# A change to a kernel

A Trainium2 kernel in raw Bass. Each change is traced through the code before it is run; then its result is given, and at the end why.

## The inputs

From the reference program:

~~~python
kernel_name = 'mk_seq_postln_d1_jaxref_r4_1a40e1'
_drawn_inputs = setup_inputs
def setup_inputs(seed: int=0):
    np.random.seed(seed)
    _w = jnp.asarray
    def _L0_attn_setup():
        import jax, jax.numpy as jnp
        import numpy as np
        import math
        B, N, E, D = (4, 2048, 256, 64)
        key = jax.random.key(seed)
        kx, kq, kk, kv, ko = jax.random.split(key, 5)
        x = jax.random.normal(kx, (B, N, E), dtype=jnp.float32)
        wq = jnp.sign(jax.random.normal(kq, (D, E), dtype=jnp.float32)) / math.sqrt(E)
        wk = jnp.sign(jax.random.normal(kk, (D, E), dtype=jnp.float32)) / math.sqrt(E)
        wv = jnp.sign(jax.random.normal(kv, (D, E), dtype=jnp.float32)) / math.sqrt(E)
        wo = jnp.sign(jax.random.normal(ko, (E, D), dtype=jnp.float32)) / math.sqrt(D)
        return {'x': x, 'wq': wq, 'wk': wk, 'wv': wv, 'wo': wo}
    _L0_attn_in = _L0_attn_setup()
    def _L0_ffn_setup():
        import jax, jax.numpy as jnp
        import numpy as np
        D_IN, D_HID = (256, 1024)
        def _ternary(key, shape):
            return jax.random.randint(key, shape, -1, 2).astype(jnp.float32)
        def _tlin(x, w, s):
            return jnp.einsum('bsi,oi->bso', x, w) * s
        key = jax.random.key(seed)
        ks = jax.random.split(key, 12)
        inv = lambda fan: 1.0 / np.sqrt(fan).astype(np.float32)
        return {'x': jax.random.normal(ks[0], (4, 512, D_IN), dtype=jnp.float32), 'w1_w': _ternary(ks[1], (D_HID, D_IN)), 'w1_s': jax.random.uniform(ks[2], (D_HID,), dtype=jnp.float32) * inv(D_IN), 'w2_w': _ternary(ks[3], (D_HID, D_IN)), 'w2_s': jax.random.uniform(ks[4], (D_HID,), dtype=jnp.float32) * inv(D_IN), 'h1_w': _ternary(ks[5], (D_HID, D_HID)), 'h1_s': jax.random.uniform(ks[6], (D_HID,), dtype=jnp.float32) * inv(D_HID), 'h2_w': _ternary(ks[7], (D_HID, D_HID)), 'h2_s': jax.random.uniform(ks[8], (D_HID,), dtype=jnp.float32) * inv(D_HID), 'w3_w': _ternary(ks[9], (D_IN, D_HID)), 'w3_s': jax.random.uniform(ks[10], (D_IN,), dtype=jnp.float32) * inv(D_HID)}
    _L0_ffn_in = _L0_ffn_setup()
    _d = {'L0_attn_x': _L0_attn_in['x'], 'L0_attn_wq': _L0_attn_in['wq'], 'L0_attn_wk': _L0_attn_in['wk'], 'L0_attn_wv': _L0_attn_in['wv'], 'L0_attn_wo': _L0_attn_in['wo'], 'L0_ffn_w1_w': _L0_ffn_in['w1_w'], 'L0_ffn_w1_s': _L0_ffn_in['w1_s'], 'L0_ffn_w2_w': _L0_ffn_in['w2_w'], 'L0_ffn_w2_s': _L0_ffn_in['w2_s'], 'L0_ffn_h1_w': _L0_ffn_in['h1_w'], 'L0_ffn_h1_s': _L0_ffn_in['h1_s'], 'L0_ffn_h2_w': _L0_ffn_in['h2_w'], 'L0_ffn_h2_s': _L0_ffn_in['h2_s'], 'L0_ffn_w3_w': _L0_ffn_in['w3_w'], 'L0_ffn_w3_s': _L0_ffn_in['w3_s']}
    _x0 = _d['L0_attn_x']
    _d['L0_attn_x'] = jax.random.normal(jax.random.fold_in(jax.random.key(seed), 1), (1, 4096, 256), dtype=_x0.dtype)
    del _x0
    return _d
def setup_inputs(seed=0):
    import zlib
    import numpy as np
    out = dict(_drawn_inputs(seed))
    spreads = {}
    factors = {'L0_ffn_w1_w': 8.0,
     'L0_ffn_w1_s': 8.0,
     'L0_ffn_w2_w': 8.0,
     'L0_ffn_w2_s': 8.0,
     'L0_ffn_h1_w': 8.0,
     'L0_ffn_h1_s': 8.0,
     'L0_ffn_h2_w': 8.0,
     'L0_ffn_h2_s': 8.0,
     'L0_ffn_w3_w': 8.0,
     'L0_ffn_w3_s': 8.0}
    for name, (base, spread) in spreads.items():
        noise = np.random.default_rng([zlib.crc32(name.encode()), seed]).standard_normal(out[name].shape)
        drawn = base * np.exp(spread * noise) if base else spread * noise
        out[name] = jnp.asarray(drawn.astype(out[name].dtype))
    for name, factor in factors.items():
        out[name] = (out[name] * factor).astype(out[name].dtype)
    return out
~~~

## The kernel

This version passes the check below. Parts that the changes do not touch are left out, as marked.

~~~python
import math
import concourse.bass as bass
from concourse import mybir
from contextlib import ExitStack
P = 128
TOK, E, D, HID = 4096, 256, 64, 1024
BLK = 512
NB = TOK // BLK
NP = NB // 2
TPB = BLK // P
EC = E // P
HC = HID // P
# ... lines 13 to 15 left out
CTX_SCALE = math.sqrt(3.0 / D)
NCST = 2
WCH = 1024
W1_AT, W2_AT = 0, EC * HID
NPROD = 7
USES = 18
SLOTS = 3
NU = 2 * KH
BITS = 3 * KH
BIT_ORDER = [("wkv", 0), ("wq", 0), ("whole", 0), ("w12", 0), ("w12", 1), ("whole", 1), ("whole", 2), ("sums", 0), ("whole", 3),
             ("sums", 1), ("whole", 4), ("sums", 2), ("sums", 3), ("whole", 5), ("sums", 4),
             ("whole", 6), ("whole", 7), ("sums", 5), ("sums", 6), ("sums", 7), ("w3", 0), ("w3", 1)]
def n_bits(what, i):
    upto = BIT_ORDER.index((what, i)) + 1
    return sum(2 if kind == "sums" else 1 for kind, _ in BIT_ORDER[:upto])
# ... lines 31 to 39 stand in the diff
    return (0, 1, 2, 3, 4, 5) if p % 2 == 0 else (1, 0, 3, 2, 5, 4)
def homes(p, l):
    a, b, c, d, e, f = quarters(p)
    return (a, b, c, d, e, f) if l == 0 else (f, e, b, a, c, d)
def slot_of(p, u):
    return (u - 2 if p == NP - 1 and u >= 16 else u) % SLOTS
# ... lines 46 to 51 left out
def build(nc, xT_in, xr_in, wkv_src, wq_in, wo_in, w1_in, w2_in, h1_in, h2_in, w3_src, sc_in, s3_in, out):
# ... lines 53 to 55 left out
    with ctx:
        def sem(name):
            return ctx.enter_context(nc.semaphore(name))
# ... lines 59 to 70 left out
        w3 = sb("w3", [P, HC, E], f32r)
# ... lines 72 to 77 left out
        R = [sb(f"R{i}", [P, 2, KH, BLK], f32r) for i in range(SLOTS)]
        xr_at = top[0]
        xr = sb("xr", [P, 4, TPB * E])
        x1T_at = top[0]
        x1T = [sb(f"x1T{i}", [P, 2, EC, BLK], f32r) for i in range(2)]
        qs = [sb(f"qs{i}", [P, BLK], f32r) for i in range(2)]
# ... lines 84 to 86 left out
        T1s = sb("T1s", [2 * D, 2, E], f32r)
        beside5_at = top[0]
        s3b = sb("s3b", [P, E])
        sb("beside5_rest", [P, BLK - E])
        sc = sb("sc", [P, 4, HC])
        ident = sb("ident", [P, P])
        ones = sb("ones", [P, 1])
        nhalf = sb("nhalf", [P, TPB])
        eps = sb("eps", [P, TPB])
        nones = sb("nones", [P, TPB])
        shift = sb("shift", [P, 2, TPB])
        st = [sb(f"st{i}", [P, 2, TPB, 6]) for i in range(2)]
        mv = [sb(f"mv{i}", [P, 2, TPB, 2]) for i in range(2)]
        ve = [sb(f"ve{i}", [P, 2, TPB]) for i in range(2)]
        rstd = [sb(f"rstd{i}", [P, 2, TPB]) for i in range(2)]
# ... lines 102 to 124 left out
        ps = ctx.enter_context(nc.psum_tensor("ps", [P, 8, BLK], f32))
        A, B = 0, 4
# ... lines 127 to 132 left out
        xT_here = [sem(f"xT_in{f}") for f in range(NB)]
        q_raw, q_stored = sem("q_raw"), sem("q_stored")
        wq_rounded, xhi_done, xlo_done = sem("wq_rounded"), sem("xhi_done"), sem("xlo_done")
        xf_in = [sem(f"xf_in{i}") for i in range(4)]
# ... lines 137 to 151 left out
        q_ready, qhi_done, qlo_done = sem("q_ready"), sem("qhi_done"), sem("qlo_done")
        op_tile, op_ready, tr_ready = sem("op_tile"), sem("op_ready"), sem("tr_ready")
# ... lines 154 to 166 left out
        last_norm = [sem(f"last_norm{i}") for i in range(2)]
        tile_scaled = sem("tile_scaled")
        tile_sum = [sem(f"tile_sum{i}") for i in range(2)]
        tile_stats = [sem(f"tile_stats{i}") for i in range(2)]
        tile_aggr = [sem(f"tile_aggr{i}") for i in range(2)]
        tile_ve = [sem(f"tile_ve{i}") for i in range(2)]
        tile_rstd = [sem(f"tile_rstd{i}") for i in range(2)]
# ... lines 174 to 192 left out
        def xf_rows(b):
            return 16 if b < 4 else 48
        UNIT_STORED = 32
        def rows_bank(b):
            if b < NB - 2:
                return A + 2 * (b % 2)
            return B + 2 * (b % 2)
# ... lines 200 to 205 stand in the diff
            return x.rearrange("p (t c n) -> p c t n", c=EC, t=TPB)
# ... lines 207 to 213 stand in the diff
        def _(sp):
            sources = (h1_in, h2_in)
            def load_xT(f):
                sp.dma_start(xT[f][:, :], xT_in[:, f * TPB * E:(f + 1) * TPB * E]).then_inc(xT_here[f], 16)
            def store_q(b):
                sp.wait_ge(q_raw, b - 1)
                sp.dma_start(q_dram[:, b - 4, :], q_stage[b - 4][:, :]).then_inc(q_stored, 16)
            def load_q(b):
                sp.wait_ge(q_stored, 16 * (NB - 4))
                sp.dma_start(xr[:, b % 4, 0:BLK], q_dram[:, b - 4, :]).then_inc(xf_in[b % 4], 16)
            def load_rows(b):
                sp.dma_start(xr[:, b % 4, :], xr_in[:, b * TPB * E:(b + 1) * TPB * E]).then_inc(xf_in[b % 4], 16)
            def load_rows_late(b):
                sp.wait_ge(qlo_done, b + 1)
# ... lines 228 to 260 left out
            def store_block(b):
                if b == NB - 2:
# ... lines 263 to 265 left out
                sp.dma_start(out[:, b * TPB * E:(b + 1) * TPB * E], xr[:, b % 4, :]).then_inc(stored[b % 2], 16)
            sp.dma_start(xT[0][:, 0:E], xT_in[:, 0:E]).then_inc(x_first, 16)
            sp.dma_start(xT[0][:, E:TPB * E], xT_in[:, E:TPB * E]).then_inc(xT_here[0], 16)
            load_xT(1)
            for f in range(2, NB):
# ... lines 271 to 324 left out
            for p in range(1, NP):
# ... lines 326 to 338 left out
                if p < NP - 1:
                    for b in (2 * p + 2, 2 * p + 3):
                        sp.wait_ge(qlo_done, b + 1)
# ... lines 342 to 344 left out
            store_block(NB - 2)
            for q in range(TPB):
                sp.wait_ge(*((tile_norm[1], q + 1) if q < TPB - 1 else (last_norm[1], 1)))
                at = (NB - 1) * TPB * E + q * E
                sp.dma_start(out[:, at:at + E], xr[:, 3, q * E:(q + 1) * E]).then_inc(stored[1], 16)
# ... lines 350 to 352 left out
        def _(pool):
            nc.gpsimd.memset(ident[:, :], 0.0).then_inc(made, 1)
            pool.wait_ge(made, 1)
            nc.gpsimd.affine_select(out=ident[:, :], in_=ident[:, :], compare_op=ALU.not_equal, fill=1.0, base=0,
                                    pattern=[[-1, P]], channel_multiplier=1).then_inc(made, 1)
            nc.gpsimd.memset(ones[:, :], 1.0).then_inc(made, 1)
            nc.gpsimd.memset(nhalf[:, :], -0.5).then_inc(made, 1)
            nc.gpsimd.memset(eps[:, :], EPS).then_inc(made, 1)
# ... lines 361 to 363 left out
            def combine_first(i):
                w11, w21, _, w22 = (unit[i][:, a, :] for a in range(4))
                pool.wait_ge(unit_in[i], 16)
                pool.wait_ge(bits_done, n_bits("whole", i))
                if i >= 6:
                    pool.wait_ge(h_made, 2 * HC)
                nc.gpsimd.tensor_tensor(beside[i][:, :], w11, w21, ALU.subtract).then_inc(combo_step, 1)
                pool.wait_ge(combo_step, 3 * i + 1)
                nc.gpsimd.tensor_tensor(w21, w21, w22, ALU.add).then_inc(combo_step, 1)
            def combine_second(i):
                w11, w21, w12_, _ = (unit[i][:, a, :] for a in range(4))
                pool.wait_ge(combo_step, 3 * i + 2)
                nc.gpsimd.tensor_tensor(w11, w21, w11, ALU.subtract).then_inc(combo_step, 1)
                pool.wait_ge(combo_step, 3 * i + 3)
                nc.gpsimd.tensor_tensor(w12_, w12_, w11, ALU.subtract).then_inc(combos_made, 1)
            def combine(i):
                combine_first(i)
                combine_second(i)
            def inverse_deviation(ln, n):
                k = (n - ln) % 2
                pool.wait_ge(aggr_done[ln], n)
                nc.gpsimd.tensor_tensor(ve[ln][:, k, :], mv[ln][:, k, :, 1], eps[:, :], ALU.add).then_inc(ve_done[ln], 1)
                pool.wait_ge(ve_done[ln], n)
                nc.gpsimd.tensor_tensor(rstd[ln][:, k, :], ve[ln][:, k, :], nhalf[:, :], ALU.pow).then_inc(rstd_done[ln], 1)
            def lo_of_last(c):
# ... lines 389 to 391 left out
                nc.gpsimd.tensor_tensor(r[:, 1, c, :], quarter[operand_home(p, u)][:, c, :], r[:, 0, c, :].bitcast(f32),
                                        ALU.subtract).then_inc(lo_tail, 1)
            def shift_of_block():
                pool.wait_ge(tile_norm[0], ACT_TILES[0])
                nc.gpsimd.tensor_tensor(shift[:, 0, :], mv[1][:, 0, :, 0], nones[:, :], ALU.mult).then_inc(shift_half, 1)
                pool.wait_ge(shift_half, 1)
                pool.wait_ge(rstd_done[1], NB - 1)
                nc.gpsimd.tensor_tensor(shift[:, 0, :], shift[:, 0, :], rstd[1][:, 0, :], ALU.mult).then_inc(shift_done, 1)
            def shift_of_tile(ln, q):
                pool.wait_ge(tile_rstd[ln], q + 1)
# ... lines 402 to 414 stand in the diff
                else:
                    pool.wait_ge(gelu_done, n_gelu(2 * p, (0, 1, 3, 2)[which], c))
            def differences(p, l):
                L = 2 * p + l
                x11, _, x12, x22, t2 = (quarter[i] for i in homes(p, l)[:5])
                for c in range(KH):
                    quarter_made(p, l, 0, c)
                    quarter_made(p, l, 2, c)
                    nc.gpsimd.tensor_tensor(x12[:, c, :], x12[:, c, :], x11[:, c, :], ALU.subtract).then_inc(t_done, 1)
# ... lines 424 to 427 left out
                    elif p > 0:
# ... lines 429 to 432 left out
                    nc.gpsimd.tensor_tensor(t2[:, c, :], x22[:, c, :], x12[:, c, :], ALU.subtract).then_inc(t_done, 1)
            def further_differences(p, l):
                L, u0 = 2 * p + l, NPROD * l
                x11, x21, _, _, t2 = (quarter[i] for i in homes(p, l)[:5])
                for c in range(KH):
                    pool.wait_ge(lo_done, n_split(p, u0, c))
                    pool.wait_ge(t_done, n_t(L, 2 * c + 1))
                    nc.gpsimd.tensor_tensor(x11[:, c, :], t2[:, c, :], x11[:, c, :], ALU.subtract).then_inc(t_done, 1)
                for c in range(KH):
                    pool.wait_ge(lo_done, n_split(p, u0 + 1, c))
                    nc.gpsimd.tensor_tensor(x21[:, c, :], x21[:, c, :], t2[:, c, :], ALU.subtract).then_inc(t_done, 1)
            combine(0)
            inverse_deviation_tilewise(0)
            combine(1)
            combine_first(2)
            inverse_deviation(0, 1)
            pool.wait_ge(norm_done[0], 1)
            combine_second(2)
            combine(3)
            combine(4)
            for p in range(NP):
                differences(p, 0)
                if p > 0:
                    inverse_deviation(1, 2 * p)
                further_differences(p, 0)
                if p == 0:
                    for i in range(KH + 1, NU):
                        combine(i)
# ... lines 461 to 472 left out
        def _(act):
# ... lines 474 to 483 left out
            def copy_kvt(f):
                act.wait_ge(kvt_ready, f - 1)
                nc.scalar.copy(kvT[f % 2][:, :], ps[:, KV_BANK[f], :]).then_inc(kvt_out, 1)
# ... lines 487 to 498 left out
            def bits_of_whole(i):
                act.wait_ge(unit_in[i], 16)
                bits(unit[i][:, 0:3:2, :].bitcast(u16).rearrange("p a (n two) -> p a n two", two=2)[:, :, :, 0], 1 + i // KH, i % KH)
# ... lines 502 to 510 left out
            def raw_q(b):
                act.wait_ge(q_ready, b + 1)
                nc.scalar.copy(xr[:, b, 0:BLK] if b < 4 else q_stage[b - 4][:, :], ps[:, Q_BANK[b], :]).then_inc(q_raw, 1)
            def hi_of_q(b):
                if b < 2:
                    act.wait_ge(q_ready, b + 1)
                elif b == 2:
                    act.wait_ge(op_tile, TPB)
                else:
                    act.wait_ge(op_ready, max(b - 2, 1))
                if b in (2, 3):
                    act.wait_ge(q_raw, b - 1)
                elif b >= 4:
                    act.wait_ge(xf_in[b % 4], Q_HERE)
                nc.scalar.copy(qs[b % 2][:, :], ps[:, Q_BANK[b], :] if b < 2 else xr[:, b % 4, 0:BLK]).then_inc(qhi_done, 1)
            def hi_of_transposed(b, bank):
                act.wait_ge(tr_ready, b + 1)
                if b in (2, 3):
                    act.wait_ge(unit_out[b + 4], UNIT_STORED)
                for c in range(EC):
                    nc.scalar.copy(x1T[b % 2][:, 0, c, :], ps[:, bank + c, :]).then_inc(trhi_done, 1)
# ... lines 532 to 538 stand in the diff
                    act.wait_ge(h_made, HC * beta + j - 1)
                if beta == 2 and j == 0:
                    act.wait_ge(unit_out[6], UNIT_STORED)
                    act.wait_ge(unit_out[7], UNIT_STORED)
                nc.scalar.activation(sg[:, j % 2, :], ps[:, base + (2 * j) % 4, :], ACT.Silu, scale=sc[:, 0, j:j + 1]).then_inc(silu_done, 1)
            def slot_free(p, u):
# ... lines 545 to 552 left out
                elif u < 2 * NPROD:
                    act.wait_ge(prod, n_prod(2 * p + u // NPROD, u % NPROD, KH - 1))
                elif u < 16:
                    act.wait_ge(w3a, p + 1)
                elif u == 16:
# ... lines 558 to 560 left out
            def hi(p, u, c):
# ... lines 562 to 564 left out
                elif n in (2, 3, 4, 5):
                    act.wait_ge(t_done, n_t(L, t_of(n, c)))
                elif u < NPROD:
# ... lines 568 to 575 left out
            def copy_out(L, i, j):
# ... lines 577 to 579 left out
                elif L > 0:
# ... lines 581 to 588 left out
                nc.scalar.copy(U[:, 1 if i == 2 else 0, j, :], ps[:, B + j, :]).then_inc(cp_done, 1)
            def gelu(p, l, i, j):
# ... lines 591 to 593 left out
                if i == 0:
# ... lines 595 to 598 left out
                    elif p > 0:
# ... lines 600 to 616 left out
                nc.scalar.activation(quarter[dst][:, j, :], src, ACT.Gelu, scale=sc[:, 2 + l, chunk:chunk + 1]).then_inc(gelu_done, 1)
            def hidden(p, l):
# ... lines 619 to 639 left out
                for j in range(KH):
                    copy_out(L, 2, j)
                    hi(p, u0 + 5, j)
                    if L == 0 and j == 1:
                        bits_of_whole(7)
                if more:
                    for i in range(2):
# ... lines 647 to 650 left out
                        else:
                            hi_of_transposed(2 * p + 2 + i, A + 2 * i)
# ... lines 653 to 670 left out
                for j in range(KH):
# ... lines 672 to 674 left out
                    elif not more:
# ... lines 676 to 679 left out
            nc.scalar.activation(rstd[1][:, 0, 0:1], ones[:, :], ACT.Silu)
# ... lines 681 to 697 left out
            raw_q(3)
            for f in range(5, NB):
                copy_kvt(f)
            bits_of_whole(0)
            raw_q(4)
            act.wait_ge(t1_ready, 1)
            nc.scalar.activation(T1s[:, 0, :], ps[:, 3, 0:E], ACT.Copy, scale=CTX_SCALE).then_inc(t1_hi, 1)
            for i in range(2):
                bits_of_w12(i)
            bits_of_whole(1)
            for q in range(ACT_TILES[0]):
                normalise_tile(0, 0, q, q + 1, tile_norm[0])
            raw_q(5)
            raw_q(6)
            hi_of_transposed(0, 6)
            raw_q(7)
            act.wait_ge(cst_in, 16 * NCST)
            for j in range(HC):
                silu(0, j, A)
                if j == 0:
                    bits_of_whole(2)
                if 2 <= j <= 3:
                    bits_of_sums(0, range(j - 2, j - 1))
                if j == TR1_AFTER:
                    hi_of_transposed(1, 6)
                if j >= KH:
                    hi(0, 0, j - KH)
                if j == 5:
                    bits_of_whole(3)
            for j in range(HC):
                silu(1, j, A)
                if j <= 1:
                    bits_of_sums(1, range(j, j + 1))
                if j == 2:
                    bits_of_whole(4)
# ... lines 733 to 735 left out
            nc.scalar.activation(rstd[1][:, 0, 0:1], ones[:, :], ACT.Gelu)
            for p in range(NP):
                hidden(p, 0)
                hidden(p, 1)
                if p < NP - 1:
                    beta = 2 * p + 2
                    for j in range(HC):
                        silu(beta, j, B)
                        hi(p, 15 + j // KH, j % KH)
                    for j in range(HC):
                        silu(beta + 1, j, B)
# ... lines 747 to 752 left out
            for q in range(TPB):
                normalise_tile(1, NB - 2, q, ACT_TILES[0] + 1, tail_norm)
            for q in range(TPB - 1):
                normalise_tile(1, NB - 1, q, ACT_TILES[0] + q + 2, tile_norm[1])
        @block.vector
        def _(dve):
            def flag_out(s):
                dve.wait_ge(flagsum, s + 1)
                nc.vector.tensor_reduce(fsum[:, s:s + 1], flag_at(s), AX.X, ALU.max).then_inc(fsum_done, 1)
                dve.wait_ge(fsum_done, s + 1)
                nc.vector.tensor_scalar(flag[:, s:s + 1], fsum[:, s:s + 1], 0.0, None, ALU.is_gt).then_inc(flag_done, 1)
            def lo_of_q(b):
                lower = slice(D, 2 * D)
                raw = ps[lower, Q_BANK[b], :] if b < 2 else xr[lower, b % 4, 0:BLK]
                dve.wait_ge(qhi_done, b + 1)
                nc.vector.tensor_tensor(qs[b % 2][lower, :], raw, qs[b % 2][lower, :].bitcast(f32), ALU.subtract).then_inc(qlo_done, 1)
            def low_x(f):
# ... lines 770 to 772 left out
                nc.vector.tensor_tensor(tiles_of(xlo[f]), tiles_of(xT[f]), xhi[f % 4].bitcast(f32).rearrange("p c (t n) -> p c t n", t=TPB),
                                        ALU.subtract).then_inc(xlo_done, 1)
            def lo_of_transposed(b, bank):
                for c in range(EC):
                    dve.wait_ge(trhi_done, b * EC + (c + 1))
                    nc.vector.tensor_tensor(x1T[b % 2][:, 1, c, :], ps[:, bank + c, :], x1T[b % 2][:, 0, c, :].bitcast(f32),
                                            ALU.subtract).then_inc(trlo_done, 1)
            def residual1(b, bank):
                dve.wait_ge(op_ready, b)
                dve.wait_ge(xf_in[b % 4], xf_rows(b))
                nc.vector.tensor_tensor(xr[:, b % 4, :], ps[:, bank:bank + 2, :].rearrange("p a n -> p (a n)"),
                                        xr[:, b % 4, :], ALU.add).then_inc(sum_done[0], 1)
            def residual2(b):
# ... lines 786 to 791 left out
                nc.vector.tensor_tensor(scaled, rows_of(b), s3b[:, :].unsqueeze(1).broadcast_to([P, TPB, E]),
                                        ALU.mult).then_inc(w3_used, 1)
                dve.wait_ge(w3_used, b + 1)
                nc.vector.tensor_tensor(xr[:, b % 4, :], scaled.rearrange("p t e -> p (t e)"), xr[:, b % 4, :],
                                        ALU.add).then_inc(sum_done[1], 1)
            def stats(ln, b, n, tiles=range(TPB)):
                y = xr[:, b % 4, :].rearrange("p (t e) -> p t e", e=E)
                dve.wait_ge(sum_done[ln], n)
                if n > 2:
                    dve.wait_ge(norm_done[ln], n - 2)
                elif b == 2:
                    dve.wait_ge(tile_norm[0], ACT_TILES[0])
                    dve.wait_ge(last_norm[0], TPB - ACT_TILES[0])
                for q in tiles:
                    last = nc.vector.bn_stats(st[ln][:, b % 2, q, :], y[:, q, :])
                if tiles[-1] < TPB - 1:
                    return
                last.then_inc(stats_done[ln], 1)
                dve.wait_ge(stats_done[ln], n)
                for q in range(TPB):
                    last = nc.vector.bn_aggr(mv[ln][:, b % 2, q, :], st[ln][:, b % 2, q, :])
                last.then_inc(aggr_done[ln], 1)
            def normalise(ln, b, n):
                y = xr[:, b % 4, :].rearrange("p (t e) -> p t e", e=E)
                dve.wait_ge(rstd_done[ln], n)
                for q in range(TPB):
                    last = nc.vector.tensor_scalar(y[:, q, :], y[:, q, :], mv[ln][:, b % 2, q, 0:1], rstd[ln][:, b % 2, q:q + 1],
                                                   ALU.subtract, ALU.mult)
                last.then_inc(norm_done[ln], 1)
            def gate(p, beta, j, base):
# ... lines 822 to 825 left out
                nc.vector.scalar_tensor_tensor(quarter[dst][:, j % KH, :], ps[:, base + (2 * j + 1) % 4, :], sc[:, 1, j:j + 1],
                                               sg[:, j % 2, :], ALU.mult, ALU.mult).then_inc(h_made, 1)
            def lo(p, u, c):
                r = R[slot_of(p, u)]
                dve.wait_ge(hi_done, n_split(p, u, c))
                nc.vector.tensor_tensor(r[:, 1, c, :], quarter[operand_home(p, u)][:, c, :], r[:, 0, c, :].bitcast(f32),
                                        ALU.subtract).then_inc(lo_done, 1)
# ... lines 833 to 838 left out
            def add_first(L, j):
                dve.wait_ge(cp_done, n_copy(L, 0, j))
                dve.wait_ge(prod, n_prod(L, 1, j))
                nc.vector.tensor_tensor(U[:, 0, j, :], ps[:, A + j, :], U[:, 0, j, :], ALU.add).then_inc(add_done, 1)
            def add_fourth(L, j):
                dve.wait_ge(cp_done, n_copy(L, 2, j))
                dve.wait_ge(prod, n_prod(L, 5, j))
                nc.vector.tensor_tensor(U[:, 1, j, :], ps[:, A + j, :], U[:, 1, j, :], ALU.add).then_inc(add_done, 1)
            def add_third(L, j):
                dve.wait_ge(cp_done, n_copy(L, 1, j))
                dve.wait_ge(prod, n_prod(L, 6, j))
                nc.vector.tensor_tensor(U[:, 0, j, :], ps[:, A + j, :], U[:, 0, j, :], ALU.add).then_inc(add_done, 1)
            def hidden(p, l):
# ... lines 852 to 880 left out
                if more:
                    for i in range(2):
# ... lines 883 to 886 left out
                        else:
                            lo_of_transposed(a + i, A + 2 * i)
                for j in range(KH):
                    lo(p, u0 + 6, j)
                if L == 0:
                    flag_out(4)
                for j in range(KH + 1):
                    if j < KH:
                        add_fourth(L, j)
                    if L == 0 and j == KH - 1:
                        residual1(a, B)
                    if j > 0:
                        lo(p, u0 + 7, j - 1)
                if L == 0:
                    residual1(b, B + 2)
                if l == 0 and p > 0 and more:
                    residual1(a, B)
                    residual1(b, B + 2)
                if p == 0 and l == 1:
                    flag_out(6)
# ... lines 907 to 909 left out
                if l == 1 and not more:
                    residual2(NB - 2)
# ... lines 912 to 917 left out
                else:
                    for j in range(KH):
                        add_third(L, j)
                        if j < 2:
                            stats(1, NB - 2, NB - 1, (range(2), range(2, TPB))[j])
# ... lines 923 to 930 left out
            for f in range(NB):
# ... lines 932 to 934 left out
                nc.vector.tensor_copy(kv[f % 2][:, :], ps[:, KV_BANK[f], :]).then_inc(kv_out, 1)
                if f == 0:
                    low_x(0)
                    flag_out(0)
                elif f == 1:
# ... lines 940 to 944 left out
                elif f <= 4:
                    if f == 4:
                        lo_of_q(1)
                    low_x(f + 3)
            dve.wait_ge(et_ready, NB)
            nc.vector.tensor_copy(ET[:, :, :], ps[0:D, 2, 0:D].unsqueeze(1).broadcast_to([D, 2, D])).then_inc(et_out, 1)
            dve.wait_ge(t1_ready, 1)
# ... lines 952 to 981 stand in the diff
            for j in range(HC):
                gate(0, 0, j, A)
                if j == 0:
                    stats(0, 1, 1)
                if j == 2:
# ... lines 987 to 991 left out
            for j in range(HC):
                if j == KH:
                    dve.wait_ge(q_stored, 16 * (NB - 4))
                gate(0, 1, j, A)
                if j == 0:
                    lo(0, 0, KH - 1)
                if j == 5:
                    flag_out(2)
                if j % 2 == 1:
                    both_parts(j // 2)
            for p in range(NP):
                hidden(p, 0)
                hidden(p, 1)
                if p < NP - 1:
                    beta = 2 * p + 2
                    for j in range(HC):
                        gate(p + 1, beta, j, B)
# ... lines 1009 to 1012 left out
                    for j in range(HC):
                        gate(p + 1, beta + 1, j, B)
                        if j < KH:
                            lo(p, 17, j)
                        else:
# ... lines 1018 to 1024 stand in the diff
                for n in pieces:
# ... lines 1026 to 1033 stand in the diff
                    last = nc.tensor.matmul(ps[:, Q_BANK[b], :], wqr[:, c, :] if view is exact else wq[:, c, :], view(x),
                                            start=part == 0 and c == 0, stop=part == 1 and c == 1)
                    if part == 1 and c == 1:
                        last.then_inc(q_ready, 1)
            def kv_products(f):
                if f == 0:
# ... lines 1040 to 1043 left out
                for q in range(TPB):
                    if f == 0 and q == 1:
                        pe.wait_ge(xT_here[0], 16)
                    for c in range(EC):
                        last = nc.tensor.matmul(ps[:, f % 2, q * P:(q + 1) * P], xt[:, q, c, :], wkv[:, c, :],
                                                start=c == 0, stop=c == EC - 1)
                last.then_inc(kv_ready, 1)
            def kv_transposed(f, view):
                if f > 2:
                    pe.wait_ge(kv_out, f - 2)
                for part in range(2):
                    pe.wait_ge(*((xhi_done, f + 1) if part == 0 else (xlo_done, n_xlo(f))))
                    for c in range(EC):
                        x = xhi[f % 4][:, c, :] if part == 0 else tiles_of(xlo[f])[:, c, :, :]
                        last = nc.tensor.matmul(ps[:, KV_BANK[f], :], wkvr[:, c, :] if view is exact else wkv[:, c, :], view(x),
                                                start=part == 0 and c == 0, stop=part == 1 and c == 1)
                last.then_inc(kvt_ready, 1)
            def kv_turned(f):
                pe.wait_ge(kvt_out, f - 1)
                for q in range(TPB):
                    last = nc.tensor.transpose(ps[:, KV_BANK[f], q * P:(q + 1) * P], kvT[f % 2][:, q * P:(q + 1) * P], ident[:, :])
                last.then_inc(kv_ready, 1)
            def energy(f):
                pe.wait_ge(kv_out, f + 1)
                for q in range(TPB):
                    k, v = kv[f % 2][:, q * P:q * P + D], kv[f % 2][:, q * P + D:(q + 1) * P]
                    last = nc.tensor.matmul(ps[0:D, 2, 0:D], v, k, start=(f == 0 and q == 0),
                                            stop=(f == NB - 1 and q == TPB - 1))
                last.then_inc(et_ready, 1)
# ... lines 1073 to 1084 stand in the diff
                    last = attention_tile(b, q, to(q))
                last.then_inc(op_ready, 1)
            def transposed_tile(b, q, bank):
                y = xr[:, b % 4, :].rearrange("p (t e) -> p t e", e=E)
                for c in range(EC):
                    last = nc.tensor.transpose(ps[:, bank + c, q * P:(q + 1) * P], y[:, q, c * P:(c + 1) * P], ident[:, :])
                return last
            def transposes(b, bank):
                pe.wait_ge(norm_done[0], b)
                for q in range(TPB):
                    last = transposed_tile(b, q, bank)
                last.then_inc(tr_ready, 1)
            def flag_sum(s):
                pe.wait_ge(bits_done, n_bits(*(("wq", 0), ("w12", 1), ("whole", KH - 1), ("sums", KH - 1), ("whole", NU - 1),
                                               ("sums", NU - 1), ("w3", 1))[s]))
                if s < FLAGS - 1:
                    row, col, n = ((0, BITS - 2, 2), (0, 0, 2), (1, 0, KH), (1, KH, 2 * KH), (2, 0, KH), (2, KH, 2 * KH))[s]
                    at = lowf[:, row, col:col + n]
                else:
                    at = lowf[:, :, :].rearrange("p s c -> p (s c)")
                nc.tensor.matmul(flag_at(s), ones[:, :], at, start=True, stop=True).then_inc(flagsum, 1)
# ... lines 1106 to 1124 left out
            def l1_free(beta, t):
                p = beta // 2
                if t >= 4:
                    u = t - 4
                    pe.wait_ge(silu_done if u % 2 == 0 else h_made, HC * beta + u // 2 + 1)
                elif beta % 2 == 1:
# ... lines 1131 to 1138 stand in the diff
                    l1_free(beta, t)
                    if beta == 0 and t < 2:
                        pe.wait_ge(w12_in[t % 2], 16)
                    for n in range(2 * EC):
                        c, part = (n % EC, n // EC) if t == 0 else (n // 2, n % 2)
                        if t == 0:
                            pe.wait_ge((trhi_done, trlo_done)[part], beta * EC + (c + 1))
                        w = view(w12[:, at + c * HID + j * P:at + c * HID + (j + 1) * P])
                        last = nc.tensor.matmul(ps[:, base + t % 4, :], w, view(x1T[beta % 2][:, part, c, :]),
                                                start=n == 0, stop=n == 2 * EC - 1)
                    last.then_inc(l1_tile, 1)
                    if side is not None:
                        side(t)
            def bank_free(p, l, n, j):
                L = 2 * p + l
                if n == 0 and l == 0:
# ... lines 1155 to 1157 left out
                    elif j == 0:
                        pe.wait_ge(h_made, 2 * HC * (p + 1))
                elif n == 0:
# ... lines 1161 to 1163 left out
                elif n == 1 and l == 0:
# ... lines 1165 to 1169 left out
                elif n == 1:
                    pe.wait_ge(add_done, n_add(L - 1, 2, j))
                elif n in (2, 3, 4):
                    pe.wait_ge(cp_done, n_copy(L, n - 2, j))
                elif n == 5:
# ... lines 1175 to 1179 left out
            def product(p, l, n, view, side=None):
                L, u = 2 * p + l, NPROD * l + n
                g = NPROD * L + n
                bank = B if n in (0, 2, 3, 4) else A
                for j in range(KH):
                    if L == 0 and n == 0 and j == KH - 1:
                        pe.wait_ge(h_made, 2 * HC)
                        flag_sum(3)
                    if L == 1 and n == 1 and j == 0:
                        pe.wait_ge(add_done, n_add(0, 2, KH - 1))
                        flag_sum(5)
# ... lines 1191 to 1195 left out
                    for k in range(KH):
# ... lines 1197 to 1199 left out
                        for part in range(2):
                            last = nc.tensor.matmul(ps[:, bank + j, :], w, view(R[slot_of(p, u)][:, part, k, :]),
                                                    start=n in (0, 1, 5) and k == 0 and part == 0,
                                                    stop=n in (1, 4, 6) and k == KH - 1 and part == 1, skip_group_check=True)
                    last.then_inc(prod, 1)
# ... lines 1205 to 1245 left out
            def w3_half(b, half, view):
# ... lines 1247 to 1256 left out
                for k in range(KH):
                    pe.wait_ge(lo_done, n_split(p, u, k))
                    w = view(w3[:, at + k, :])
                    for q in range(TPB):
                        for part in range(2):
                            last = nc.tensor.matmul(rows_of(b)[:, q, :], view(slot[:, part, k, q * P:(q + 1) * P]), w,
                                                    start=first and k == 0 and part == 0 and q % 2 == 0,
                                                    stop=not first and k == KH - 1 and part == 1, skip_group_check=True)
                if u == 15:
                    last.then_inc(w3a, 1)
                if u == 16:
                    last.then_inc(w3c, 1)
                if u == 17:
                    last.then_inc(w3b, 1)
            def w3_last(view):
                p, L = NP - 1, 2 * NP - 1
                def tile(u, q, chunks=range(KH)):
# ... lines 1274 to 1277 left out
                    for k in chunks:
                        if q == 0:
                            pe.wait_ge(*((lo_tail, k + 1) if first else (lo_done, n_split(p, 16, k))))
                        for part in range(2):
                            last = nc.tensor.matmul(tail_rows(q), view(slot[:, part, k, q * P:(q + 1) * P]), view(w3[:, at + k, :]),
                                                    start=first and k == 0 and part == 0, stop=not first and k == KH - 1 and part == 1,
                                                    skip_group_check=True)
                    if not first and KH - 1 in chunks:
                        last.then_inc(w3b, 1)
# ... lines 1287 to 1297 left out
            keep_clock(WARM_START, 3)
# ... lines 1299 to 1301 left out
            flag_sum(0)
            kv_products(1)
            energy(0)
            def front(view):
                pe.wait_ge(wq_rounded, 1)
                pe.wait_ge(wkv_rounded, 1)
                q_pieces(range(4), view)
                for f in range(2, NB):
                    kv_transposed(f, view)
                    if f <= Q_BETWEEN:
                        q_pieces(range(4 * (f - 1), 4 * f), view)
# ... lines 1313 to 1318 left out
                kv_turned(NB - 1)
                energy(NB - 2)
                q_pieces(range(16, 18), view)
                energy(NB - 1)
                pe.wait_ge(cst_in, 16 * NCST)
                q_pieces(range(18, 20), view)
                pe.wait_ge(et_out, 1)
# ... lines 1326 to 1347 stand in the diff
            def first_l1(view):
                def side(t):
                    if t == 2 * TR1_AFTER + 1:
                        pe.wait_ge(trlo_done, EC)
                        transposes(1, 6)
                def flag_side(t):
                    if t == HC:
                        pe.wait_ge(trlo_done, 2 * EC)
                        flag_sum(2)
                for q in range(TPB):
                    last = transposed_first(q)
                last.then_inc(tr_ready, 1)
                attention_half(0)
                attention_half(1).then_inc(op_ready, 1)
                l1(0, A, view, side)
                l1(1, A, view, flag_side)
# ... lines 1364 to 1366 left out
            def rest(view):
                for p in range(NP):
# ... lines 1369 to 1371 left out
                    if p < NP - 1:
                        l1(2 * p + 2, B, view)
# ... lines 1374 to 1376 left out
                        l1(2 * p + 3, B, view)
# ... lines 1378 to 1384 left out
def kernel(**inputs):
# ... lines 1386 to 1390 left out
    x = get("attn_x").reshape(P, NB, TPB, E)
    arrays = {
        "xT": x.reshape(P, NB, TPB, EC, P).transpose(4, 1, 2, 3, 0).reshape(P, TOK * EC),
        "x_rows": x.reshape(P, NB * TPB * E),
# ... lines 1395 to 1401 left out
        "w3T": get("ffn_w3_w").T.reshape(HC, P, E).transpose(1, 0, 2).reshape(P, HC * E),
# ... lines 1403 to 1408 left out
    out = nc.dram_tensor("out", (P, NB * TPB * E), mybir.dt.float32, kind="ExternalOutput").ap()
# ... lines 1410 to 1412 left out
~~~

## The check

Each version is built for the chip and then run in the instruction-level simulator with its race detector on. The run must end, and the outputs must be finite and agree with the reference within bounds. A version can fail by a data race, a semaphore race, a deadlock, NaN or inf, wrong values, a read of memory that it has not written, or a refusal by the build. The simulator fills memory that was never written with NaN and refuses most reads of bytes that still belong to an earlier tile.

## Change 1, to the kernel above

~~~diff
--- before.py
+++ after.py
@@ -31,9 +31,10 @@
 WARM_START = 7
 TR1_AFTER = 4
 ACT_TILES = (1, 3)
+TILE_GROUPS = (((0, 1), (1, 2), (2, 4)), ((0, 1), (1, 2), (2, 3), (3, 4)))
 Q_BETWEEN = 4
 FLAGS = 7
-Q_BANK = (4, 5, 6, 7, 5, 4, 5, 3)
+Q_BANK = (4, 5, 6, 7, 5, 4, 2, 3)
 KV_BANK = (0, 1, 3, 0, 1, 3, 0, 1)
 WARM_MIDDLE = 5
 def quarters(p):
@@ -200,6 +201,8 @@
         def rows_of(b):
             at = rows_bank(b)
             return ps[:, at:at + 2, :].rearrange("p a n -> p (a n)").rearrange("p (t e) -> p t e", e=E)
+        def first_rows(q):
+            return ps[:, q // 2, q % 2 * E:(q % 2 + 1) * E]
         def tail_rows(q):
             return ps[:, (B + 2, B + 3, A, A + 1)[q], 0:E]
         def tiles_of(x):
@@ -207,7 +210,7 @@
         def low_halves(ap):
             return ap.bitcast(u16).rearrange("p (n two) -> p n two", two=2)[:, :, 0]
         def flag_at(s):
-            bank = (A + 3, A, B + 3, A + 3, B + 3, A + 3, B)[s]
+            bank = (A + 3, B + 1, B + 3, A + 3, B + 3, A + 3, B)[s]
             return ps[0:1, bank, 0:(2, 2, KH, 2 * KH, KH, 2 * KH, 4 * BITS)[s]]
         block = ctx.enter_context(nc.Block())
         @block.sync
@@ -402,13 +405,13 @@
                 nc.gpsimd.tensor_scalar(shift[:, ln, q:q + 1], mv[ln][:, ln, q, 0:1], rstd[ln][:, ln, q:q + 1], -1.0,
                                         ALU.mult, ALU.mult).then_inc(shift_done, 1)
             def inverse_deviation_tilewise(ln):
-                for q in range(TPB):
-                    pool.wait_ge(tile_aggr[ln], q + 1)
-                    nc.gpsimd.tensor_tensor(ve[ln][:, ln, q:q + 1], mv[ln][:, ln, q, 1:2], eps[:, 0:1], ALU.add).then_inc(tile_ve[ln], 1)
-                    pool.wait_ge(tile_ve[ln], q + 1)
-                    nc.gpsimd.tensor_tensor(rstd[ln][:, ln, q:q + 1], ve[ln][:, ln, q:q + 1], nhalf[:, 0:1], ALU.pow).then_inc(tile_rstd[ln], 1)
-                    if q < ACT_TILES[ln]:
-                        shift_of_tile(ln, q)
+                for n, (a, z) in enumerate(TILE_GROUPS[ln]):
+                    pool.wait_ge(tile_aggr[ln], z)
+                    nc.gpsimd.tensor_tensor(ve[ln][:, ln, a:z], mv[ln][:, ln, a:z, 1], eps[:, a:z], ALU.add).then_inc(tile_ve[ln], 1)
+                    pool.wait_ge(tile_ve[ln], n + 1)
+                    nc.gpsimd.tensor_tensor(rstd[ln][:, ln, a:z], ve[ln][:, ln, a:z], nhalf[:, a:z], ALU.pow).then_inc(tile_rstd[ln], 1)
+                    if a < ACT_TILES[ln]:
+                        shift_of_tile(ln, a)
             def quarter_made(p, l, which, c):
                 if l == 0:
                     pool.wait_ge(h_made, HC * (2 * p + which // 2) + KH * (which % 2) + c + 1)
@@ -532,7 +535,7 @@
             def normalise_tile(ln, b, q, n, done):
                 y = xr[:, b % 4, q * E:(q + 1) * E]
                 act.wait_ge(shift_done, n)
-                nc.scalar.activation(y, y, ACT.Identity, bias=shift[:, b % 2, q:q + 1], scale=rstd[ln][:, b % 2, q:q + 1]).then_inc(done, 1)
+                nc.scalar.activation(y, first_rows(q) if ln == 0 else y, ACT.Identity, bias=shift[:, b % 2, q:q + 1], scale=rstd[ln][:, b % 2, q:q + 1]).then_inc(done, 1)
             def silu(beta, j, base):
                 act.wait_ge(l1_tile, 2 * HC * beta + 2 * j + 1)
                 if beta > 0 or j >= 2:
@@ -952,30 +955,26 @@
             dve.wait_ge(t1_hi, 1)
             nc.vector.scalar_tensor_tensor(T1s[:, 1, :], ps[:, 3, 0:E], CTX_SCALE, T1s[:, 0, :].bitcast(f32),
                                            ALU.mult, ALU.subtract).then_inc(t1_lo, 1)
-            def normalised_tilewise(ln, b, add, between=None):
-                y = xr[:, b % 4, :].rearrange("p (t e) -> p t e", e=E)
-                for q in range(TPB):
-                    add(q, y[:, q, :]).then_inc(tile_sum[ln], 1)
-                    dve.wait_ge(tile_sum[ln], q + 1)
-                    nc.vector.bn_stats(st[ln][:, ln, q, :], y[:, q, :]).then_inc(tile_stats[ln], 1)
-                    dve.wait_ge(tile_stats[ln], q + 1)
-                    nc.vector.bn_aggr(mv[ln][:, ln, q, :], st[ln][:, ln, q, :]).then_inc(tile_aggr[ln], 1)
-                if between is not None:
-                    between()
-                for q in range(ACT_TILES[ln], TPB):
-                    dve.wait_ge(tile_rstd[ln], q + 1)
-                    nc.vector.tensor_scalar(y[:, q, :], y[:, q, :], mv[ln][:, ln, q, 0:1], rstd[ln][:, ln, q:q + 1],
-                                            ALU.subtract, ALU.mult).then_inc(last_norm[ln], 1)
-            def attention_residual(q, y):
-                dve.wait_ge(op_tile, q + 1)
-                return nc.vector.tensor_tensor(y, ps[:, q, 0:E], y, ALU.add)
+            def tile_statistics(ln, q, y):
+                nc.vector.bn_stats(st[ln][:, ln, q, :], y).then_inc(tile_stats[ln], 1)
+                dve.wait_ge(tile_stats[ln], q + 1)
+                nc.vector.bn_aggr(mv[ln][:, ln, q, :], st[ln][:, ln, q, :]).then_inc(tile_aggr[ln], 1)
+            def tile_normalised(ln, b, q, y, group):
+                dve.wait_ge(tile_rstd[ln], group + 1)
+                nc.vector.tensor_scalar(xr[:, b % 4, q * E:(q + 1) * E], y, mv[ln][:, ln, q, 0:1], rstd[ln][:, ln, q:q + 1],
+                                        ALU.subtract, ALU.mult).then_inc(last_norm[ln], 1)
             def down_residual(q, y):
                 dve.wait_ge(w3b, NP - 1 + q + 1)
                 nc.vector.tensor_tensor(scaled[:, q, :], tail_rows(q), s3b[:, :], ALU.mult).then_inc(tile_scaled, 1)
                 dve.wait_ge(tile_scaled, q + 1)
                 return nc.vector.tensor_tensor(y, scaled[:, q, :], y, ALU.add)
-            dve.wait_ge(xf_in[0], xf_rows(0))
-            normalised_tilewise(0, 0, attention_residual, lambda: flag_out(1))
+            for q in range(TPB):
+                dve.wait_ge(op_tile, q + 1)
+                tile_statistics(0, q, first_rows(q))
+            tile_normalised(0, 0, 1, first_rows(1), 1)
+            flag_out(1)
+            for q in range(2, TPB):
+                tile_normalised(0, 0, q, first_rows(q), 2)
             lo_of_transposed(0, 6)
             residual1(1, 4)
             dve.wait_ge(cst_in, 16 * NCST)
@@ -1018,7 +1017,12 @@
                             lo(p + 1, 0, j - KH)
                     for c in range(KH):
                         lo(p + 1, 1, c)
-            normalised_tilewise(1, NB - 1, down_residual)
+            for q in range(TPB):
+                y = xr[:, 3, q * E:(q + 1) * E]
+                down_residual(q, y).then_inc(tile_sum[1], 1)
+                dve.wait_ge(tile_sum[1], q + 1)
+                tile_statistics(1, q, y)
+            tile_normalised(1, NB - 1, TPB - 1, xr[:, 3, (TPB - 1) * E:TPB * E], TPB - 1)
         @block.tensor
         def _(pe):
             def q_pieces(pieces, view):
@@ -1026,8 +1030,8 @@
                     b, part, c = n // 4, n // 2 % 2, n % 2
                     if part == 0 and c == 0:
                         pe.wait_ge(xhi_done, b + 1)
-                        if b >= 4:
-                            pe.wait_ge(*((qlo_done, 2), (qlo_done, 1), (q_raw, 3), (tile_sum[0], TPB))[b - 4])
+                        if b in (4, 5):
+                            pe.wait_ge(qlo_done, 6 - b)
                     if part == 1 and c == 0:
                         pe.wait_ge(xlo_done, n_xlo(b))
                     x = xhi[b % 4][:, c, :] if part == 0 else tiles_of(xlo[b])[:, c, :, :]
@@ -1073,12 +1077,17 @@
             def keep_clock(n, bank):
                 for _ in range(n):
                     nc.tensor.matmul(ps[:, bank, :], zeros[:, 0:P], zeros[:, :], start=True, stop=True)
-            def attention_tile(b, q, to):
+            def attention_tile(b, q, to, alone=True):
                 for part in range(2):
                     if b == 0 and q == 0:
                         pe.wait_ge((t1_hi, t1_lo)[part], 1)
-                    last = nc.tensor.matmul(to, qs[b % 2][:, q * P:(q + 1) * P], T1s[:, part, :], start=part == 0, stop=part == 1)
+                    last = nc.tensor.matmul(to, qs[b % 2][:, q * P:(q + 1) * P], T1s[:, part, :], start=alone and part == 0, stop=part == 1,
+                                            skip_group_check=not alone)
                 return last
+            def first_x(q):
+                if q == 0:
+                    pe.wait_ge(xf_in[0], xf_rows(0))
+                nc.tensor.matmul(first_rows(q), ident[:, :], xr[:, 0, q * E:(q + 1) * E], start=True, stop=False, skip_group_check=True)
             def attention_out(b, to):
                 pe.wait_ge(qlo_done, b + 1)
                 for q in range(TPB):
@@ -1131,8 +1140,8 @@
                     pe.wait_ge(silu_done if t % 2 == 0 else h_made, HC * (beta - 1) + HC - 1 + t // 2)
                 elif beta > 0:
                     pe.wait_ge(gelu_done, n_gelu(2 * p - 1, 1, t))
-                elif t == 3:
-                    pe.wait_ge(q_raw, NB - 2)
+                elif t >= 2:
+                    pe.wait_ge(q_raw, NB - 5 + t)
             def l1(beta, base, view, side=None):
                 for t in range(2 * HC):
                     j, at = t // 2, (W1_AT, W2_AT)[t % 2]
@@ -1326,22 +1335,20 @@
                 pe.wait_ge(fsum_done, 1)
                 nc.tensor.matmul(ps[:, 3, 0:E], ET[:, :, :].rearrange("p a d -> p (a d)"), wo[:, :],
                                  start=True, stop=True).then_inc(t1_ready, 1)
-                q_pieces(range(20, 24), view)
+                for q in range(TPB):
+                    first_x(q)
                 pe.wait_ge(qlo_done, 1)
                 for q in range(TPB):
-                    attention_tile(0, q, ps[:, q, 0:E]).then_inc(op_tile, 1)
-                q_pieces(range(24, 28), view)
-                pe.wait_ge(q_raw, 2)
-                keep_clock(WARM_MIDDLE, 7)
-                pe.wait_ge(tile_sum[0], 1)
+                    attention_tile(0, q, first_rows(q), alone=False).then_inc(op_tile, 1)
+                q_pieces(range(20, 32), view)
+                pe.wait_ge(q_raw, 3)
                 flag_sum(1)
-                q_pieces(range(28, 32), view)
             def transposed_first(q):
                 pe.wait_ge(*((tile_norm[0], q + 1) if q < ACT_TILES[0] else (last_norm[0], q - ACT_TILES[0] + 1)))
                 return transposed_tile(0, q, 6)
             def attention_half(h):
                 pe.wait_ge(qlo_done, 2)
-                pe.wait_ge(q_raw, 4 + h)
+                pe.wait_ge(q_raw, 4)
                 for q in (2 * h, 2 * h + 1):
                     last = attention_tile(1, q, ps[:, 4 + h, q % 2 * E:(q % 2 + 1) * E])
                 return last
~~~

### Trace

1. Hunks in order.
 - Constants: `TILE_GROUPS` added; `Q_BANK[6]` goes from 5 to 2.
 - `first_rows(q)`: bank q//2, columns q%2*256 to +256.
 - `flag_at(1)`: bank 0 becomes bank 5.
 - `inverse_deviation_tilewise`: groups of tiles; `tile_ve`, `tile_rstd` count groups.
 - `normalise_tile`: for ln 0 ScalarE reads PSUM `first_rows(q)`, writes `xr`.
 - VectorE helpers: statistics of block 0 read PSUM; the add of x and its `tile_sum[0]` are gone.
 - VectorE tail: block 7 unrolled, add kept.
 - `q_pieces`: waits kept for b 4 and 5 only.
 - `attention_tile(alone)`, `first_x`: x enters PSUM by an identity matmul, and attention accumulates on it.
 - `l1_free`: t 2 and 3 wait on `q_raw`.
 - `front`: new order, `keep_clock(WARM_MIDDLE, 7)` dropped.
 - `attention_half`: `q_raw` 4 for both halves.

2. Group counts. For ln 0 the groups are (0,1), (1,2), (2,4). Pool waits `tile_aggr` 1, 2, 4 and raises `tile_rstd[0]` to 1, 2, 3. `tile_normalised(0, 0, 1, ..., 1)` waits 2, and tiles 2 and 3 wait 3. `shift_of_tile(0, 0)` waits `tile_rstd` 1. For ln 1 every group is one tile, so `tile_normalised(1, ..., TPB - 1)` waits 4, and shifts for a = 0, 1, 2 wait 1, 2, 3. Operands are [P, 1] or [P, 2] on both sides. Closed by `pool.wait_ge(tile_ve[ln], n + 1)`.

3. Query banks. `store_q(b)` waits `q_raw` b-1, so `raw_q(4..7)` give counts 3, 4, 5, 6.
 - b=5 uses bank 4, last read by `lo_of_q(0)`: wait `qlo_done` 6-5 = 1. b=4 uses bank 5: wait 2.
 - b=6 uses bank 2, which held the energy sums. VectorE copies them to `ET`, and the PE has passed `pe.wait_ge(et_out, 1)`.
 - b=7 uses bank 3, which held T1. The PE has passed `(t1_hi, t1_lo)[part]` in `attention_tile(0, 0, ...)`.
 - `l1_free`: t=2 waits 5 (bank 2 copied by `raw_q(6)`), t=3 waits 6 (bank 3 copied by `raw_q(7)`).
 - `attention_half`: bank 5 is free at 3 and bank 4 at 4, so 4 covers both.
 The dropped waits are replaced.

4. Flag 1 in bank 5. `flag_sum(1)` follows `pe.wait_ge(q_raw, 3)`, so q of block 4 has been copied out. `attention_half(1)` later overwrites columns 0 to 511 of bank 5. Is the flag read by then? VectorE runs `flag_out(1)` before normalising tiles 2 and 3, and it waits on its own `fsum_done`. The PE reaches `attention_half` only after `transposed_first(3)`, which waits `last_norm[0]` 3. That closes it.

5. Does the new order deadlock? PE: four `first_x`, four attention tiles, q 5 to 7, flag 1, then transposes. ScalarE waits in `normalise_tile` for `shift_done` 1, which needs Pool, which needs VectorE statistics of tile 0, which need `op_tile` 1. None of these needs `raw_q(5)`. `flag_sum(1)` needs `raw_q(4)` and the w12 bits, both earlier than `normalise_tile` on ScalarE. No cycle appears.

6. Sources of `first_x`. `xr[:, 0, ...]` comes from the row load, covered by `pe.wait_ge(xf_in[0], xf_rows(0))` with value 16. `ident` was already an operand of `kv_turned` on the same queue. Both operands are SBUF, [128,128] and [128,256], and the output fits half a bank. Banks 0 and 1 were last read as KV banks for f=6 and f=7; `energy(7)` waits `kv_out` 8. Normalised rows overwrite `xr` only after `op_tile`, raised by a later matmul; matmuls complete in program order by the Trainium skill's TensorE page. Inputs and previous owners are settled.

7. Accumulation in `first_rows`. The lines are `nc.tensor.matmul(first_rows(q), ident[:, :], xr[...], start=True, stop=False, skip_group_check=True)` for q = 0..3, then `attention_tile(0, q, first_rows(q), alone=False)`, whose start is `alone and part == 0`, hence False. Do the four starts interfere?
 - q=0: start in bank 0 clears the bank's bits, writes columns 0-255 with x0 and sets those bits.
 - q=1: start in bank 0 again. By the Trainium skill's PSUM page, a starting matmul clears the written-bits of the whole 2 KiB bank on the quadrants it writes, whichever columns it writes. Bits of columns 0-255 become clear while the data x0 stay. Columns 256-511 receive x1 with bits set.
 - q=2 and q=3 do the same in bank 1: tile 2's bits are clear, tile 3's are set.
 - Attention tile 0, part 0, start False: bits of columns 0-255 are clear, so it overwrites x0 and sets the bits. Part 1 adds to part 0. The tile ends as attention alone, without x.
 - Attention tile 1: bits are set, so both parts add to x1. Correct.
 - Tile 2 loses x like tile 0; tile 3 is correct.
 `skip_group_check=True` does not change the bits. The neighbouring code for two tiles per bank, in `w3_half`, sets start only with `q % 2 == 0`; `first_x` has no such term.

8. Does anything restore x? `tile_statistics(0, q, first_rows(q))` takes statistics straight from PSUM. `normalise_tile` reads `first_rows(0)` and `tile_normalised` reads `first_rows(2)` into `xr`, replacing the loaded rows. The old `attention_residual` add is gone. So 128 tokens of tile 0 and 128 of tile 2 carry LayerNorm(attention) in place of LayerNorm(x + attention). x has unit variance and is a full residual term. The difference runs on through the FFN and the second residual to `out`. The values are written and remain finite, and eps guards the variance.

9. Bank sharing in time. `op_tile` 1 releases VectorE's `bn_stats` on bank 0 while the PE may be writing tile 1 in bank 0. ScalarE's read of tile 0 may also meet VectorE's read of tile 1. The Trainium skill's PSUM page calls that a collision between engines on the same bank and quadrant, even at disjoint columns. The bytes are disjoint, and `op_tile` orders each tile's own write and read. Whether this simulator reports disjoint columns of one bank is not settled by the code, and the overlap depends on timing. It remains a possible second fault.

10. Remaining places. The block 7 tail keeps `tile_sum[1]` before statistics and its last normalisation. `tile_sum[0]` has no remaining waiter in the printed lines: the waits in `q_pieces` and `front` went with it. `bn_stats` and `tensor_scalar` take one PSUM tensor input each, which is legal for VectorE.

11. Weighing. The second start in each shared bank clears the first tile's bits on every schedule, since all four `first_x` precede all attention tiles on one in-order queue. The bank overlap of step 9 is only possible. The forecast is a run that ends with finite outputs that are wrong in tiles 0 and 2 of block 0.

Verdict before the run: it gives wrong values (chance of passing: 4 in 100).

### Result

The version failed with a data race.

~~~text
PsumBankConflict: PSUM bank conflict (core 0): DVE READ(ps) and the earlier PE WRITE(ps) both use PSUM bank 0, partitions 0-31, and nothing orders them: the earlier instruction is PE instruction #133 and engine DVE is only synchronized with PE instructions through #131.
Prior Instruction I-4665 :  PE Matmult out=[dt.float32@ps_set+256:[[4096, 128], [1, 256]]] in=[dt.float32r@T1s_69_set+256:[[512, 128], [1, 256]], dt.float32r@qs0_65_set+128:[[512, 128], [1, 128]]] start_tensor_calc=False stop_tensor_calc=True tile_size=(128, 128) tile_position=(0, 0)  update:S[op_tile]++1
Current Instruction I-3007 : DVE BNStats wait:S[op_tile]>=1 out=[dt.float32@st0_79_set:[[48, 128], [1, 6]]] in=[dt.float32@ps_set:[[4096, 128], [1, 256]]]  update:S[tile_stats0]++1
~~~

## Trying a fix

Step 9 found this: `BNStats` on `ps` bank 0 waits `op_tile` 1, while PE #133 writes offset 256, tile 1; DVE is synchronized only through #131. ScalarE's bank 0 read needs ordering against VectorE's too. Step 7's start in `first_x` is mended as well.

~~~diff
--- before.py
+++ after.py
@@ -535,4 +535,6 @@
             def normalise_tile(ln, b, q, n, done):
                 y = xr[:, b % 4, q * E:(q + 1) * E]
+                if ln == 0:
+                    act.wait_ge(tile_stats[0], q + 2 - q % 2)
                 act.wait_ge(shift_done, n)
                 nc.scalar.activation(y, first_rows(q) if ln == 0 else y, ACT.Identity, bias=shift[:, b % 2, q:q + 1], scale=rstd[ln][:, b % 2, q:q + 1]).then_inc(done, 1)
@@ -970,6 +972,7 @@
                 return nc.vector.tensor_tensor(y, scaled[:, q, :], y, ALU.add)
             for q in range(TPB):
-                dve.wait_ge(op_tile, q + 1)
+                dve.wait_ge(op_tile, q + 2 - q % 2)
                 tile_statistics(0, q, first_rows(q))
+            dve.wait_ge(tile_norm[0], ACT_TILES[0])
             tile_normalised(0, 0, 1, first_rows(1), 1)
             flag_out(1)
@@ -1088,5 +1091,5 @@
                 if q == 0:
                     pe.wait_ge(xf_in[0], xf_rows(0))
-                nc.tensor.matmul(first_rows(q), ident[:, :], xr[:, 0, q * E:(q + 1) * E], start=True, stop=False, skip_group_check=True)
+                nc.tensor.matmul(first_rows(q), ident[:, :], xr[:, 0, q * E:(q + 1) * E], start=q % 2 == 0, stop=False, skip_group_check=True)
             def attention_out(b, to):
                 pe.wait_ge(qlo_done, b + 1)
~~~

VectorE waits `op_tile` 2, 2, 4, 4, so each bank is fully written before it is read. ScalarE reads tile 0 after `tile_stats[0]` 2, and VectorE reads tile 1 again only after `tile_norm[0]` 1. One start per bank keeps x. The new waits form no cycle: ScalarE needs only the statistics, which precede VectorE's new wait. The main risk is a hidden fault among the moved query banks or in left-out lines. Chance of passing: 80 in 100.

The patched version passed the check.

The run confirms that the patches together pass; the version was not run on a chip. No run tested the `start=q % 2 == 0` line or the waits between ScalarE and VectorE alone. The patch cures both faults, keeps x in PSUM and gives up overlap inside banks 0 and 1. The forecast leaves out that `normalise_tile` also waits `shift_done`, which Pool raises after `tile_aggr[0]` 1; that chain also starts from VectorE's statistics of tile 0, before its new wait, so no cycle appears there either.

## Why change 1 failed

The deciding rule comes from the message and from the Trainium skill's PSUM page: two engines must not touch one bank in the same quadrant without an order, even at different columns. Before the change, `ps[:, q, 0:E]` gave each tile its own bank under the same `op_tile` wait.

A chip would be harmed too when the accesses overlap: the skill page states an error status and mostly wrong data for colliding reads.

The trace in hindsight. Step 9 saw the pair but misjudged it: "Whether this simulator reports disjoint columns of one bank is not settled by the code". It treated the collision as a matter of timing, although the check lists a race detector and the PSUM page guards by bank × quadrant. Step 11 then ranked it below step 7 as "only possible", although the order is missing on every schedule and the race is met before any output is compared.

Step 7's fault stands by the PSUM page. No run shows it alone: the race came first, and the patched version mends both together.

To carry over. When a change packs two tiles into one PSUM bank, check that every two accesses to that bank and quadrant by different engines are ordered one way or the other, whatever their columns: a read of the first tile against the matmuls of the second, and the reads of two engines against each other. Then rank an unordered pair there above a values fault that needs the run to finish.
